# A change to a kernel

A Trainium2 kernel in raw Bass. Each change is traced through the code before it is run; then its result is given, and at the end why.

## The inputs

From the reference program:

~~~python
kernel_name = 'mk_gnn_resnorm_d2_gnn_r8_608ab7'
~~~

The reference program's inputs, by name, type and shape:

~~~text
x: float32 [1250, 512]
src: int32 [21250]
dst: int32 [21250]
edge_attr_128: float32 [21250, 128]
edge_attr_4: float32 [21250, 4]
edge_attr_8: float32 [21250, 8]
L0_gnn_W_up0: float32 [128, 128]
L0_gnn_W_up1: float32 [128, 128]
L0_gnn_W_mlp1: float32 [8, 64]
L0_gnn_W_mlp2: float32 [64, 64]
L0_gnn_W_mlp3: float32 [64, 64]
L0_gnn_W_mlp4: float32 [64, 512]
L0_gnn_W_out0: float32 [256, 128]
L0_gnn_W_out1: float32 [256, 128]
L1_gnn_We: float32 [3, 128, 512]
L1_gnn_be: float32 [3, 512]
L1_gnn_eps: float32 [3]
L1_gnn_W1: float32 [3, 512, 512]
L1_gnn_b1: float32 [3, 512]
L1_gnn_W2: float32 [3, 512, 512]
L1_gnn_b2: float32 [3, 512]
L1_gnn_gamma: float32 [3, 512]
L1_gnn_beta: float32 [3, 512]
L1_gnn_Wf: float32 [512, 512]
L1_gnn_bf: float32 [512]
~~~

## The kernel

This version passes the check below. Parts that the changes do not touch are left out, as marked.

~~~python
from contextlib import ExitStack
import concourse.bass as bass
from concourse import mybir
ALU = mybir.AluOpType
ACT = mybir.ActivationFunctionType
AX_X = mybir.AxisListType.X
F32 = mybir.dt.float32
F32R = mybir.dt.float32r
BF16 = mybir.dt.bfloat16
I32 = mybir.dt.int32
P = 128
QT = 4
RT = 3
QE = QT * P
SILU_2MOM = 1.679177
AVG_NEIGHBORS = 10.0
LN_EPS = 1e-5
RANGE_WORDS = 4
def build(nc, x, x_planes, src_t, dst_t, ea_t, ya, ef_t, W_up0, W_up1, W_m1, W_m2, W_m3, W_m4, W_out0, W_out1,
          We, We_next, be, be_next, eps, W1, b1, W2, b2, gamma, beta, Wf, bf, out):
    N, D = out.shape
    NT = x.shape[0] // P
    NP = NT * P
    ET = src_t.shape[1]
    NQ = ET // QT
    L = We.shape[0]
    MUL = W_up0.shape[0]
    HID = W_m2.shape[0]
    RB = W_m1.shape[0]
    FC = D // P
    PAIRS = NT // 2
    LAST_ROWS = N - (NT - 1) * P
    assert MUL == P and D == 512 and NT % 2 == 0 and 2 * HID == P and ea_t.shape[0] == P
    table_up = nc.dram_tensor("table_up", (NP, D), F32, kind="Internal").ap()
    table_h = nc.dram_tensor("table_h", (NP, D), F32, kind="Internal").ap()
    ea_parts = nc.dram_tensor("ea_parts", (ET, P, 2 * P), F32, kind="Internal").ap()
    with ExitStack() as ctx:
        def sb(name, shape, dt=F32):
            return ctx.enter_context(nc.sbuf_tensor(name, shape, dt))
        def sem(name):
            return ctx.enter_context(nc.semaphore(name))
        bank = [ctx.enter_context(nc.psum_tensor(f"bank{k}", [P, 512], F32)) for k in range(8)]
# ... lines 43 to 54 left out
        sums = sb("sums", [P, NT, 2 * D])
        idx = sb("idx", [P, QT], I32)
        gat = sb("gat", [P, QT, D])
        pre = sb("pre", [P, QT, D])
        e_parts = sb("e_parts", [P, QT, 2, D], F32R)
# ... lines 60 to 102 left out
        def carve(n):
            taken[0] += n
            return scratch[:, taken[0] - n:taken[0]]
# ... lines 106 to 115 left out
        s_blk, s_wb = sem("blocks_zeroed"), sem("block_weights_loaded")
        s_iota, s_const = sem("iota_made"), sem("consts_made")
        s_ind, s_cnt = sem("indicators_made"), sem("counts_made")
        s_d = sem("dve_chain")
# ... lines 120 to 127 left out
        s_tpw = sem("tpw_multiplied")
        s_g0 = [sem(f"first_gathered{j}") for j in range(QT)]
        s_idx0 = sem("first_idx_copied")
        s_msg, s_w2s, s_p2, s_dot = sem("messages_made"), sem("w2s_made"), sem("p2_made"), sem("dot_chain")
# ... lines 132 to 144 left out
        s_ea = [sem(f"ea_loaded{j}") for j in range(QT)]
        s_g1 = [sem(f"gathered{j}") for j in range(QT)]
        s_idx1 = sem("idx_copied")
        s_a, s_add, s_hi, s_lo, s_full = (sem("edge_multiplied"), sem("pre_made"), sem("e_hi_made"), sem("e_lo_made"),
# ... lines 149 to 161 left out
        block = ctx.enter_context(nc.Block())
        def node_range(eng, row, words):
            low = [0, 1, -L * NT * NQ, 0]
            high = [L * NT * NQ, L * NT * NQ, NQ, ET]
            return [eng.value_load(ranges[0:1, bass.ds(row * RANGE_WORDS + k, 1)], min_val=low[k], max_val=high[k])
                    for k in range(words)]
        def quad_of(step, off):
            return nc.s_assert_within(step + off, 0, NQ - 1,
                                      skip_runtime_bounds_check_because="the ranges are made of quads 0 .. NQ-1")
        def row_block(buffer, t, left):
            return buffer[:, bass.ds(t, 1), left:left + D].rearrange("p a n -> p (a n)")
        def rows_of(table, t):
            return table[bass.ds(t * P, P), :]
        @block.sync
        def _(sp):
# ... lines 177 to 192 left out
                sp.dma_start(wm2[g * HID:(g + 1) * HID, g * HID:(g + 1) * HID], W_m2).then_inc(s_wb, 16)
                sp.dma_start(wm3[g * HID:(g + 1) * HID, g * HID:(g + 1) * HID], W_m3).then_inc(s_wb, 16)
            sp.wait_ge(s_rng, 1)
            with sp.Fori(0, PAIRS) as i:
                for b in range(2):
                    start, end, off = node_range(sp, i * 2 + b, 3)
                    with sp.Fori(start, end) as step:
                        sp.wait_ge(s_mlp, step * 3 + 1)
                        sp.nop(nofuse=True)
                        sp.dma_start(ef_sb[:], ef_t[:, bass.ds(quad_of(step, off) * (QE // 2), QE // 2)]).then_inc(s_ef, 16)
                        sp.wait_ge(s_es_lo, step + 1)
                        sp.nop(nofuse=True)
                        sp.dma_start(ea_raw[:], ea_t[:, bass.ds(quad_of(step, off) * QE, QE)]).then_inc(s_er, 16)
            last_end = sp.value_load(ranges[0:1, (NT - 1) * RANGE_WORDS + 1:(NT - 1) * RANGE_WORDS + 2],
                                     min_val=1, max_val=L * NT * NQ)
            sp.wait_ge(s_mlp, last_end * 3 + 1)
            sp.nop(nofuse=True)
            sp.dma_start(ef_sb[:], ef_t[:, 0:QE // 2]).then_inc(s_ef, 16)
            with sp.Fori(0, PAIRS) as i:
                for b in range(2):
                    t = i * 2 + b
                    sp.wait_ge(s_h0, t + 1)
                    sp.nop(nofuse=True)
                    sp.dma_start(x_in[:, b, :], rows_of(x, t)).then_inc(s_x[b], 16)
                for b in range(2):
                    t = i * 2 + b
                    sp.wait_ge(s_rows0, t + 1)
                    sp.nop(nofuse=True)
                    sp.dma_start(rows_of(table_h, t), sums[:, bass.ds(t, 1), 0:D].rearrange("p a n -> p (a n)")).then_inc(s_tbl, 16)
            sp.wait_ge(s_esw, last_end * 16 + 16)
            sp.nop(nofuse=True)
            with sp.Fori(0, L) as l:
                with sp.Fori(0, PAIRS) as i:
                    for b in range(2):
                        start, end, off = node_range(sp, l * NT + i * 2 + b, 3)
                        with sp.Fori(start, end) as step:
                            for j in range(QT):
                                sp.wait_ge(s_a, (step + l) * QT + j + 1)
                                sp.nop(nofuse=True)
                                sp.dma_start(ea_slot[:, j, :].bitcast(F32), ea_parts[bass.ds(quad_of(step, off) * QT + j, 1), :, :]
                                             .rearrange("t p n -> p (t n)")).then_inc(s_ea[j], 16)
                done = sp.value_load(ranges[0:1, bass.ds((l * NT + NT - 1) * RANGE_WORDS + 1, 1)],
                                     min_val=1, max_val=L * NT * NQ)
                for j in range(QT):
                    sp.wait_ge(s_a, (done + l) * QT + j + 1)
                    sp.nop(nofuse=True)
                    sp.dma_start(ea_slot[:, j, :].bitcast(F32), ea_parts[j, :, :]).then_inc(s_ea[j], 16)
                sp.wait_ge(s_wsp, l * 2 + 2)
                sp.nop(nofuse=True)
                sp.dma_start(we_raw[:], We_next[bass.ds(l, 1), :, :].rearrange("a k n -> k (a n)")).then_inc(s_we, 16)
                with sp.Fori(0, NT) as t:
                    sp.wait_ge(s_rows, l * NT + t + 2)
                    sp.nop(nofuse=True)
                    sp.dma_start(rows_of(table_h, t), sums[:, bass.ds(t, 1), D:2 * D].rearrange("p a n -> p (a n)")).then_inc(s_tbl, 16)
            sp.dma_start(w1_sb[:], Wf.rearrange("(c p) n -> p c n", p=P)).then_inc(s_wf, 16)
            sp.dma_start(b1_bc[:], bf.partition_broadcast(P)).then_inc(s_wf, 16)
            with sp.Fori(0, NT - 1) as t:
                sp.wait_ge(s_frows, t + 3)
                sp.nop(nofuse=True)
                sp.dma_start(rows_of(out, t), sums[:, bass.ds(t, 1), 0:D].rearrange("p a n -> p (a n)")).then_inc(s_out, 16)
            sp.wait_ge(s_frows, NT + 2)
            sp.dma_start(out[(NT - 1) * P:N, :], sums[0:LAST_ROWS, NT - 1, 0:D]).then_inc(s_out, 16)
            sp.wait_ge(s_out, 16 * NT)
            sp.wait_ge(s_up_w, 32)
            sp.wait_ge(s_tbl, 16 * NT * (L + 1))
        @block.gpsimd
        def _(pool):
            nc.gpsimd.iota(iota_int, [[1, NP]], base=0, channel_multiplier=0).then_inc(s_iota, 1)
            nc.gpsimd.iota(q_int, [[0, NT], [1, NQ]], base=1, channel_multiplier=0).then_inc(s_iota, 1)
            nc.gpsimd.memset(ones[:], 1.0).then_inc(s_const, 1)
            nc.gpsimd.memset(zeros[:], 0.0).then_inc(s_const, 1)
            nc.gpsimd.memset(minus_half[:], -0.5).then_inc(s_const, 1)
            pool.wait_ge(s_const, 3)
            nc.gpsimd.affine_select(out=ident[:], in_=ones[:], compare_op=ALU.is_equal, fill=0.0, base=0,
                                    pattern=[[-1, P]], channel_multiplier=1).then_inc(s_const, 1)
            def gather_quad(table, column, count, freed, copied, landed):
                for j in range(0, QT, 2):
                    pool.wait_ge(freed, count * QT + j + 2)
                    nc.gpsimd.tensor_copy(idx[:, j:j + 2], src_idx[:, bass.ds(column + j, 2)]).then_inc(copied, 1)
                    pool.wait_ge(copied, count * (QT // 2) + j // 2 + 1)
                    pool.nop(nofuse=True)
                    for k in range(j, j + 2):
                        pool.indirect_dma_start(out=gat[:, k, :], out_offset=None, in_=table,
                                                in_offset=bass.IndirectOffsetOnAxis(ap=idx[:, k:k + 1], axis=0)
                                                ).then_inc(landed[k], 16)
            nc.gpsimd.memset(msg[:], 0.0).then_inc(s_msg, QT)
            nc.gpsimd.memset(e_full[:], 0.0).then_inc(s_full, 1)
            nc.gpsimd.memset(e_parts[:].rearrange("p a c n -> p (a c n)").bitcast(F32), 0.0).then_inc(s_mlo, QT)
            pool.wait_ge(s_rng, 1)
            pool.wait_ge(s_src, 16)
            pool.wait_ge(s_up_w, 32)
            with pool.Fori(0, PAIRS) as i:
                for b in range(2):
                    start, end, off = node_range(pool, i * 2 + b, 3)
                    with pool.Fori(start, end) as step:
                        gather_quad(table_up, quad_of(step, off) * QT, step, s_msg, s_idx0, s_g0)
            with pool.Fori(0, PAIRS) as i:
                for b in range(2):
                    pool.wait_ge(s_ln0, i * 2 + b + 1)
                    nc.gpsimd.tensor_tensor(rstd[:, b:b + 1], var_eps[:, b:b + 1], minus_half[:], ALU.pow).then_inc(s_rs0, 1)
            with pool.Fori(0, L) as l:
                pool.wait_ge(s_tbl, (l + 1) * (16 * NT))
                pool.nop(nofuse=True)
                with pool.Fori(0, PAIRS) as i:
                    for b in range(2):
                        start, end, off = node_range(pool, l * NT + i * 2 + b, 3)
                        with pool.Fori(start, end) as step:
                            gather_quad(table_h, quad_of(step, off) * QT, step, s_add, s_idx1, s_g1)
                with pool.Fori(0, PAIRS) as i:
                    for b in range(2):
                        pool.wait_ge(s_var, l * NT + i * 2 + b + 1)
                        nc.gpsimd.tensor_tensor(rstd[:, b:b + 1], var_eps[:, b:b + 1], minus_half[:], ALU.pow).then_inc(s_rs, 1)
            with pool.Fori(0, PAIRS) as i:
                for b in range(2):
                    pool.wait_ge(s_fvar, i * 2 + b + 3)
                    nc.gpsimd.tensor_tensor(rstd[:, b:b + 1], var_eps[:, b:b + 1], minus_half[:], ALU.pow).then_inc(s_frs, 1)
        @block.tensor
        def _(pe):
            def up_project(t):
                if t >= 4:
                    pe.wait_ge(s_up_ev, t - 3)
                for c in range(4):
                    last = nc.tensor.matmul(bank[4 + t % 4][:, c * P:(c + 1) * P], x_all[:, c, t * P:(t + 1) * P],
                                            wup[:, min(c, 1), :], start=True, stop=True)
                last.then_inc(s_up_mm, 1)
            pe.wait_ge(s_wu, 32)
            pe.wait_ge(s_xt[0], 16)
            for t in range(NT // 2):
                up_project(t)
            pe.wait_ge(s_ind, NT)
            pe.wait_ge(s_const, 4)
            for k in range(4):
                w = NT * ET // 4
                nc.tensor.matmul(bank[k][0:1, 0:w], ones[:, 0:1], ind_flat[:, k * w:(k + 1) * w],
                                 start=True, stop=True).then_inc(s_cnt, 1)
            pe.wait_ge(s_xt[1], 16)
            for t in range(NT // 2, NT):
                up_project(t)
            pe.wait_ge(s_w0, 16 * 6)
            def mlp(layer, at):
                if layer == 0:
                    pe.wait_ge(s_ef, at * 16 + 16)
                pe.wait_ge(s_silu, at * 3 + 3 + layer)
                w = (wm1, wm2, wm3)[layer]
                rhs = ef_sb[:] if layer == 0 else mlp_h[:, layer - 1, :]
                nc.tensor.matmul(bank[2 + layer % 2][:, 0:QE // 2], w[:], rhs, start=True, stop=True).then_inc(s_mlp, 1)
            def path_weights(step, j):
                g, half = j // 2, j % 2
                if j == 0:
                    pe.wait_ge(s_silu, step * 3 + 6)
                pe.wait_ge(s_msg, step * QT + j + 3)
                nc.tensor.matmul(bank[j % 2][:, :], mlp_h[g * HID:(g + 1) * HID, 2, half * P:(half + 1) * P],
                                 wm4[g * HID:(g + 1) * HID, :], start=True, stop=True).then_inc(s_tpw, 1)
            def visit_first(b, j, one_hots):
                h = one_hots[:, j, :]
                nc.tensor.matmul(bank[4 + 2 * b][:, :], h.bitcast(F32), msg[:, j, 0:D], start=False, stop=False)
                nc.tensor.matmul(bank[5 + 2 * b][:, :], h, e_parts[:, j, 1, :], start=False, stop=False)
                nc.tensor.matmul(bank[5 + 2 * b][:, :], h, e_parts[:, j, 0, :], start=False, stop=False).then_inc(s_b0, 1)
            def own_visit_first(b, j, step):
                pe.wait_ge(s_hot0, step * QT + j + 1)
                pe.wait_ge(s_mlo, step * QT + j + 1 + QT)
                visit_first(b, j, hot)
            def open_sums(banks):
                for k in banks:
                    nc.tensor.matmul(bank[k][:, :], zeros[:, 0:P], zeros[:, :], start=True, stop=False)
            def close_sums(banks, done):
                for k in banks:
                    last = nc.tensor.matmul(bank[k][:, :], zeros[:, 0:P], zeros[:, :], start=False, stop=True)
                last.then_inc(done, 1)
            pe.wait_ge(s_wb, 16 * 6)
# ... lines 363 to 368 left out
            with pe.Fori(0, PAIRS) as i:
                for b in range(2):
                    t = i * 2 + b
                    start, end = node_range(pe, t, 2)
                    pe.wait_ge(s_acc0, t + 1)
                    open_sums((4 + 2 * b, 5 + 2 * b))
# ... lines 375 to 391 left out
            def transpose_sums(t, b):
                pe.wait_ge(s_mi_a, t + 1)
                pe.wait_ge(s_mi_d, t + 1)
                for c in range(8):
                    last = nc.tensor.transpose(bank[2 * b + c // 4][:, (c % 4) * P:(c % 4 + 1) * P],
                                               m_in[:, b, c * P:(c + 1) * P], ident[:])
                last.then_inc(s_mtr, 1)
            def project(t, b):
                pe.wait_ge(s_mt_a, t + 1)
                pe.wait_ge(s_mt_d, t + 1)
                pe.wait_ge(s_h0, t + 1)
                pairs = [(0, 0, wo0, 0), (0, 1, wo0, 1)]
                for m in range(3):
                    pairs += [(1 + m, 2 + m, wo1, 0), (1 + m, 5 + m, wo1, 1)]
                for o, c, w, half in pairs:
                    last = nc.tensor.matmul(bank[4 + b][:, o * P:(o + 1) * P], m_t[:, b, c * P:(c + 1) * P],
                                            w[:, half, :], start=(half == 0), stop=(half == 1))
                last.then_inc(s_prj, 1)
# ... lines 410 to 416 left out
            for b in range(2):
                project(NT - 2 + b, b)
            def edge_products(at, count, j):
                pe.wait_ge(s_ea[j], count * 16 + 16)
                pe.wait_ge(s_add, at * QT + j + 1)
                for k, (a, w) in enumerate(((1, we_hi), (0, we_lo), (0, we_hi))):
                    last = nc.tensor.matmul(bank[j][:, :], ea_slot[:, j, a * P:(a + 1) * P], w[:],
                                            start=(k == 0), stop=(k == 2))
                last.then_inc(s_a, 1)
            def visit(b, j, step, one_hots):
                h = one_hots[:, j, :]
                if j < RT:
                    pe.wait_ge(s_lo, step * RT + j + 1)
                    nc.tensor.matmul(bank[4 + b][:, :], h, e_parts[:, j, 1, :], start=False, stop=False)
                    last = nc.tensor.matmul(bank[4 + b][:, :], h, e_parts[:, j, 0, :], start=False, stop=False)
                else:
                    pe.wait_ge(s_full, step + 1)
                    last = nc.tensor.matmul(bank[4 + b][:, :], h.bitcast(F32), e_full[:], start=False, stop=False)
                last.then_inc(s_b1, 1)
            def transposes(dst_bank, source, done):
                for c in range(FC):
                    last = nc.tensor.transpose(bank[dst_bank][:, c * P:(c + 1) * P], source[:, c * P:(c + 1) * P], ident[:])
                last.then_inc(done, 1)
            def dense(dst_bank, source_t, w, done):
                for c in range(FC):
                    last = nc.tensor.matmul(bank[dst_bank][:, :], source_t[:, c * P:(c + 1) * P], w[:, c, :],
                                            start=(c == 0), stop=(c == FC - 1))
                last.then_inc(done, 1)
            pe.wait_ge(s_h0, NT + 2)
            with pe.Fori(0, L) as l:
                pe.wait_ge(s_wsp, l * 2 + 2)
                pe.nop(nofuse=True)
                first_step = node_range(pe, l * NT, 1)[0]
                for j in range(QT):
                    edge_products(first_step, first_step + l, j)
                with pe.Fori(0, PAIRS) as i:
                    for b in range(2):
                        t = l * NT + i * 2 + b
                        start, end = node_range(pe, t, 2)
                        pe.wait_ge(s_acc1, t + 1)
                        open_sums((4 + b,))
# ... lines 458 to 466 left out
                pe.wait_ge(s_lw, l * (16 * 7) + 16 * 7)
                pe.nop(nofuse=True)
                def transpose_g(n, b):
                    pe.wait_ge(s_gi, n + 1)
                    transposes(b, g_in[:, b, :], s_gtr)
                def times_w1(n, b):
                    pe.wait_ge(s_gt, n + 1)
                    dense(2 + b, g_t[:, b, :], w1_sb, s_z1)
                def transpose_z(n, b):
                    pe.wait_ge(s_zi, n + 1)
                    transposes(4 + b, z_in[:, b, :], s_ztr)
                def times_w2(n, b):
                    pe.wait_ge(s_zt, n + 1)
                    pe.wait_ge(s_yb, n + 1)
                    dense(6 + b, z_t[:, b, :], w2_sb, s_z2)
# ... lines 482 to 497 left out
            def transpose_f(t, b):
                pe.wait_ge(s_fi, t + 1)
                transposes(b, g_in[:, b, :], s_ftr)
            def times_wf(t, b):
                pe.wait_ge(s_ft, t + 1)
                pe.wait_ge(s_fvar, t + 1)
                dense(2 + b, g_t[:, b, :], w1_sb, s_fm)
# ... lines 505 to 514 left out
        def _(act):
# ... lines 516 to 527 left out
            def silu(layer, at):
                act.wait_ge(s_mlp, at * 3 + 4 + layer)
                if layer == 2:
                    act.wait_ge(s_tpw, at * QT + QT)
                scale = float(RB) ** -0.5 if layer == 0 else SILU_2MOM * float(HID) ** -0.5
                nc.scalar.activation(mlp_h[:, layer, :], bank[2 + layer % 2][:, 0:QE // 2], ACT.Silu,
                                     scale=scale).then_inc(s_silu, 1)
            for layer in range(3):
                silu(layer, 0)
            with act.Fori(0, PAIRS) as i:
                for b in range(2):
                    t = i * 2 + b
                    start, end, off = node_range(act, t, 3)
                    with act.Fori(start, end) as step:
                        for j in range(QT):
                            act.wait_ge(s_w2s, step * QT + j + 1)
                            act.wait_ge(s_b0, (step + t) * QT + j + 1 + 2 * QT)
                            for m in range(3):
                                last = nc.scalar.mul(msg[:, j, (2 + m) * P:(3 + m) * P], w2s[:, j, :],
                                                     y_attr[:, bass.ds(quad_of(step, off) * QT + j, 1), 1 + m:2 + m]
                                                     .rearrange("p a c -> p (a c)"))
                            last.then_inc(s_p2, 1)
# ... lines 550 to 559 left out
                        act.wait_ge(s_es_lo, step + 2)
                        act.nop(nofuse=True)
                        act.dma_start(ea_parts[bass.ds(quad_of(step, off) * QT, QT), :, :].rearrange("t p n -> p t n"),
                                      ea_split.bitcast(F32).rearrange("p (t n) -> p t n", t=QT)).then_inc(s_esw, 16)
                    act.wait_ge(s_closed0, t + 1)
                    for c in range(2):
                        last = nc.scalar.copy(sums[:, bass.ds(t, 1), c * D:(c + 1) * D].rearrange("p a n -> p (a n)"),
                                              bank[4 + 2 * b + c][:, :])
                    last.then_inc(s_acc0, 1)
            def copy_sums(t, b):
                act.wait_ge(s_mtr, t + 1)
                nc.scalar.copy(m_in[:, b, 0:D], sums[:, bass.ds(t, 1), 0:D].rearrange("p a n -> p (a n)")).then_inc(s_mi_a, 1)
            def save_sums_t(t, b):
                act.wait_ge(s_mtr, t + 3)
                act.wait_ge(s_prj, t + 1)
                nc.scalar.copy(m_t[:, b, 0:D], bank[2 * b][:, :]).then_inc(s_mt_a, 1)
            def keep_first(t, b):
                act.wait_ge(s_h0, t + 3)
                nc.scalar.copy(h_first[:, bass.ds(t, 1), :], h_now[:, bass.ds(t, 1), :]).then_inc(s_h0c, 1)
            act.wait_ge(s_acc0, NT + 2)
            copy_sums(0, 0)
# ... lines 581 to 592 left out
            with act.Fori(0, L) as l:
                act.wait_ge(s_rows, l * NT + 1)
                act.nop(nofuse=True)
                act.dma_start(w1_sb[:], W1[bass.ds(l, 1), :, :].rearrange("a (c p) n -> p (a c) n", p=P)).then_inc(s_lw, 16)
                act.dma_start(w2_sb[:], W2[bass.ds(l, 1), :, :].rearrange("a (c p) n -> p (a c) n", p=P)).then_inc(s_lw, 16)
                for tile, rows in ((b1_bc, b1), (b2_bc, b2), (gamma_bc, gamma), (beta_bc, beta), (be_bc, be_next)):
                    act.dma_start(tile[:], rows[bass.ds(l, 1), :].rearrange("a n -> (a n)").partition_broadcast(P)).then_inc(s_lw, 16)
                with act.Fori(0, PAIRS) as i:
                    for b in range(2):
                        t = l * NT + i * 2 + b
                        start, end = node_range(act, t, 2)
                        with act.Fori(start, end) as step:
                            for j in range(QT):
# ... lines 606 to 611 left out
                        act.wait_ge(s_closed1, t + 1)
                        nc.scalar.copy(sums[:, bass.ds(i * 2 + b, 1), 0:D].rearrange("p a n -> p (a n)"),
                                       bank[4 + b][:, :]).then_inc(s_acc1, 1)
                def save_g_t(n, b):
                    act.wait_ge(s_gtr, n + 3)
                    act.wait_ge(s_z1, n + 1)
                    nc.scalar.copy(g_t[:, b, :], bank[b][:, :]).then_inc(s_gt, 1)
                def save_z_t(n, b):
                    act.wait_ge(s_ztr, n + 3)
                    act.wait_ge(s_z2, n + 1)
                    nc.scalar.activation(z_t[:, b, :], bank[4 + b][:, :], ACT.Relu).then_inc(s_zt, 1)
                def relu_y(n, b):
                    act.wait_ge(s_yb, n + 3)
                    nc.scalar.activation(y_buf[:, b, :], y_buf[:, b, :], ACT.Relu).then_inc(s_yr, 1)
# ... lines 626 to 636 left out
            def copy_f(t, b):
                act.wait_ge(s_rows, t + ((L - 1) * NT + 2))
                act.wait_ge(s_ftr, t + 1)
                nc.scalar.copy(g_in[:, b, :], h_now[:, bass.ds(t, 1), :].rearrange("p a n -> p (a n)")).then_inc(s_fi, 1)
            def save_f_t(t, b):
                act.wait_ge(s_ftr, t + 3)
                act.wait_ge(s_fm, t + 1)
                nc.scalar.copy(g_t[:, b, :], bank[b][:, :]).then_inc(s_ft, 1)
# ... lines 645 to 654 left out
        def _(dve):
            chain = [0]
            def link(ins):
                chain[0] += 1
                ins.then_inc(s_d, 1)
                dve.wait_ge(s_d, chain[0])
            V = nc.vector
# ... lines 662 to 671 left out
            link(V.tensor_copy(dst_f[:], dst_int[:]))
            link(V.tensor_scalar(tile_int, dst_int[:, 0:ET], P.bit_length() - 1, None, ALU.arith_shift_right))
            link(V.tensor_copy(tile_f, tile_int))
            for t in range(NT):
                V.tensor_scalar(ind[:, t, :], tile_f, float(t), None, ALU.is_equal).then_inc(s_ind, 1)
            for k in range(4):
                w = NT * ET // 4
                dve.wait_ge(s_cnt, k + 1)
                link(V.tensor_reduce(cnt[0:1, k * w // QT:(k + 1) * w // QT],
                                     bank[k][0:1, 0:w].rearrange("p (q j) -> p q j", j=QT), AX_X, ALU.add))
            (has, first, last, lo, hi, carry, flag, gt, start, count, cum, end, off, ccol, keep, cum1, prev, tmp, hn, ln) = \
                [rv[0:1, k, :] for k in range(20)]
            held = cnt.rearrange("p (t q) -> p t q", t=NT)
            link(V.tensor_scalar(held, held, 1.0, None, ALU.min))
            link(V.tensor_reduce(has, held, AX_X, ALU.max))
            link(V.tensor_tensor(cand, held, q_up, ALU.mult))
            link(V.tensor_reduce(last, cand, AX_X, ALU.max))
            link(V.tensor_scalar(last, last, -1.0, None, ALU.add))
            link(V.tensor_scalar(q_up, q_up, -1.0, float(NQ + 1), ALU.mult, ALU.add))
            link(V.tensor_tensor(cand, held, q_up, ALU.mult))
            link(V.tensor_reduce(first, cand, AX_X, ALU.max))
            link(V.tensor_scalar(first, first, -1.0, float(NQ), ALU.mult, ALU.add))
            link(V.tensor_scalar(keep, has, -1.0, 1.0, ALU.mult, ALU.add))
            link(V.tensor_tensor(hn, has, last, ALU.mult))
            link(V.tensor_tensor_scan(hi, keep, hn, 0.0, ALU.mult, ALU.add))
            link(V.memset(carry, 0.0))
            link(V.tensor_copy(carry[:, 1:NT], hi[:, 0:NT - 1]))
            link(V.tensor_tensor(ln, has, first, ALU.mult))
            link(V.tensor_tensor(tmp, keep, carry, ALU.mult))
            link(V.tensor_tensor(lo, ln, tmp, ALU.add))
            link(V.tensor_tensor(flag, lo, carry, ALU.is_equal))
            link(V.tensor_tensor(gt, hi, carry, ALU.is_gt))
            link(V.tensor_tensor(flag, flag, gt, ALU.mult))
            link(V.memset(flag[:, 0:1], 0.0))
            link(V.tensor_tensor(start, lo, flag, ALU.add))
            link(V.tensor_tensor(count, hi, start, ALU.subtract))
            link(V.tensor_scalar(count, count, 1.0, None, ALU.add))
            link(V.memset(keep, 1.0))
            link(V.tensor_tensor_scan(end, keep, count, 0.0, ALU.mult, ALU.add))
            link(V.tensor_tensor(cum, end, count, ALU.subtract))
            link(V.tensor_scalar(ccol, carry, float(QT), float(-ET), ALU.mult, ALU.add))
            link(V.tensor_tensor(ccol, ccol, flag, ALU.mult))
            link(V.tensor_scalar(ccol, ccol, float(ET), None, ALU.add))
            for l in range(L):
                if l:
                    link(V.tensor_scalar(cum, cum, end_total, None, ALU.add))
                    link(V.tensor_scalar(end, end, end_total, None, ALU.add))
                else:
                    end_total = prev[:, 0:1]
                    link(V.tensor_copy(end_total, end[:, NT - 1:NT]))
                link(V.tensor_copy(r_f[:, l, :, 0], cum))
                link(V.tensor_copy(r_f[:, l, :, 1], end))
                link(V.tensor_tensor(r_f[:, l, :, 2], start, cum, ALU.subtract))
                link(V.tensor_copy(r_f[:, l, :, 3], ccol))
            V.tensor_copy(ranges[:], r_f[:].rearrange("p l t k -> p (l t k)")).then_inc(s_rng, 1)
            dve.wait_ge(s_y, 16)
            link(V.tensor_scalar(y_attr[:], y_attr[:], SILU_2MOM * float(HID) ** -0.5, None, ALU.mult))
            dve.wait_ge(s_w0, 16 * 6)
            link(V.tensor_scalar(wo0[:, 1, :], wo0[:, 1, :], 3.0 ** -0.5, None, ALU.mult))
            link(V.tensor_scalar(eps_bc[:], eps_bc[:], 1.0, None, ALU.add))
            def one_hot(target, column, t, done):
                V.tensor_scalar(target, node_iota[:, bass.ds(t * P, P)], dst_f[:, bass.ds(column, 1)], None,
                                ALU.is_equal).then_inc(done, 1)
            dve.wait_ge(s_rng, 1)
            with dve.Fori(0, PAIRS) as i:
                for b in range(2):
                    t = i * 2 + b
                    start, end, off, carried = node_range(dve, t, 4)
                    for j in range(QT):
                        dve.wait_ge(s_b0, (start + t) * QT + j + 1)
                        one_hot(hot_c[:, j, :], carried + j, t, s_hotc0)
                    with dve.Fori(start, end) as step:
                        def low_part(j):
                            dve.wait_ge(s_mhi, step * QT + j + 1)
                            V.tensor_tensor(e_parts[:, j, 1, :], msg[:, j, D:2 * D], e_parts[:, j, 0, :].bitcast(F32),
                                            ALU.subtract).then_inc(s_mlo, 1)
                        for j in range(QT):
                            tile = step * QT + j
                            column = quad_of(step, off) * QT + j
                            y = [y_attr[:, bass.ds(column, 1), k:k + 1].rearrange("p a c -> p (a c)") for k in range(4)]
                            s = [gat[:, j, k * P:(k + 1) * P] for k in range(4)]
                            w = [bank[j % 2][:, k * P:(k + 1) * P] for k in range(4)]
                            dot_j = dot[:, j, :]
                            dve.wait_ge(s_g0[j], step * 16 + 16)
                            V.tensor_scalar(dot_j, s[1], y[1], None, ALU.mult).then_inc(s_dot, 1)
                            dve.wait_ge(s_tpw, tile + 1 + QT)
                            dve.wait_ge(s_p2, tile + 1)
                            V.tensor_tensor(w2s[:, j, :], w[1], s[0], ALU.mult).then_inc(s_w2s, 1)
                            dve.wait_ge(s_dot, tile * 3 + 1)
                            V.scalar_tensor_tensor(dot_j, s[2], y[2], dot_j, ALU.mult, ALU.add).then_inc(s_dot, 1)
                            dve.wait_ge(s_b0, (step + t) * QT + j + 1 + 2 * QT)
                            one_hot(hot[:, j, :], column, t, s_hot0)
                            V.scalar_tensor_tensor(msg[:, j, 0:P], w[0], y[0], s[0], ALU.mult, ALU.mult)
                            dve.wait_ge(s_dot, tile * 3 + 2)
                            V.scalar_tensor_tensor(dot_j, s[3], y[3], dot_j, ALU.mult, ALU.add).then_inc(s_dot, 1)
                            V.scalar_tensor_tensor(msg[:, j, 5 * P:8 * P].rearrange("p (m u) -> p m u", m=3),
                                                   w[2].unsqueeze(1).to_broadcast([P, 3, P]), y[0],
                                                   gat[:, j, P:4 * P].rearrange("p (m u) -> p m u", m=3),
                                                   ALU.mult, ALU.mult)
                            dve.wait_ge(s_dot, tile * 3 + 3)
                            V.tensor_tensor(msg[:, j, P:2 * P], w[3], dot_j, ALU.mult).then_inc(s_msg, 1)
                            if j >= 1:
                                low_part(j - 1)
                        parts = ea_split.rearrange("p (t c n) -> p t c n", t=QT, c=2)
                        dve.wait_ge(s_es_hi, step + 1)
                        V.tensor_tensor(parts[:, :, 1, :], ea_raw.rearrange("p (t n) -> p t n", t=QT),
                                        parts[:, :, 0, :].bitcast(F32), ALU.subtract).then_inc(s_es_lo, 1)
                        low_part(QT - 1)
            def row_stats(b, source, counter, base, var_done):
                V.bn_stats(stats[:, b, :], source).then_inc(counter, 1)
                dve.wait_ge(counter, base + 1)
                dve.nop(nofuse=True)
                V.bn_aggr(mean_var[:, b, :], stats[:, b, :]).then_inc(counter, 1)
                dve.wait_ge(counter, base + 2)
                V.tensor_scalar(var_eps[:, b:b + 1], mean_var[:, b, 1:2], LN_EPS, None, ALU.add).then_inc(var_done, 1)
            def copy_sums(t, b):
                dve.wait_ge(s_mtr, t + 1)
                V.tensor_copy(m_in[:, b, D:2 * D], sums[:, bass.ds(t, 1), D:2 * D].rearrange("p a n -> p (a n)")).then_inc(s_mi_d, 1)
            def save_sums_t(t, b):
                dve.wait_ge(s_mtr, t + 3)
                dve.wait_ge(s_prj, t + 1)
                V.tensor_copy(m_t[:, b, D:2 * D], bank[2 * b + 1][:, :]).then_inc(s_mt_d, 1)
            def finish_first(t, b):
                scale = (2.0 * MUL) ** -0.5 / AVG_NEIGHBORS
                dve.wait_ge(s_prj, t + 3)
                dve.wait_ge(s_x[b], (t - b) * 8 + 16)
                V.scalar_tensor_tensor(y_buf[:, b, 0:P], bank[4 + b][:, 0:P], scale, x_in[:, b, 0:P],
                                       ALU.mult, ALU.add).then_inc(s_n0, 1)
                V.scalar_tensor_tensor(y_buf[:, b, P:D].rearrange("p (v m) -> p m v", m=3),
                                       bank[4 + b][:, P:D].rearrange("p (m v) -> p m v", m=3), scale,
                                       x_in[:, b, P:D].rearrange("p (v m) -> p m v", m=3),
                                       ALU.mult, ALU.add).then_inc(s_n0, 1)
                dve.wait_ge(s_n0, t * 4 + 2)
                row_stats(b, y_buf[:, b, :], s_n0, t * 4 + 2, s_ln0)
                now = h_now[:, bass.ds(t, 1), :].rearrange("p a n -> p (a n)")
                dve.wait_ge(s_rs0, t + 1)
                V.tensor_scalar(now, y_buf[:, b, :], mean_var[:, b, 0:1], rstd[:, b:b + 1],
                                ALU.subtract, ALU.mult).then_inc(s_h0, 1)
                dve.wait_ge(s_h0, t + 3)
                dve.wait_ge(s_mi_a, t + 1)
                V.tensor_tensor(sums[:, bass.ds(t, 1), 0:D].rearrange("p a n -> p (a n)"), now, be_bc[:],
                                ALU.add).then_inc(s_rows0, 1)
            dve.wait_ge(s_acc0, NT + 2)
            copy_sums(0, 0)
            copy_sums(1, 1)
            save_sums_t(0, 0)
            with dve.Fori(0, PAIRS - 1) as i:
                for b in range(2):
                    t = i * 2 + b
                    save_sums_t(t + 1, 1 - b)
                    copy_sums(t + 2, b)
                    finish_first(t, b)
            save_sums_t(NT - 1, 1)
            for b in range(2):
                finish_first(NT - 2 + b, b)
            def split_we():
                V.tensor_copy(we_hi[:], we_raw[:]).then_inc(s_wsp, 1)
                dve.wait_ge(s_wsp, wsp_wait)
                V.tensor_tensor(we_lo[:], we_raw[:], we_hi[:].bitcast(F32), ALU.subtract).then_inc(s_wsp, 1)
            wsp_wait = 1
            dve.wait_ge(s_we, 16)
            split_we()
            with dve.Fori(0, L) as l:
                with dve.Fori(0, PAIRS) as i:
                    for b in range(2):
                        node_tile = i * 2 + b
                        t = l * NT + node_tile
                        start, end, off, carried = node_range(dve, t, 4)
                        for j in range(QT):
                            dve.wait_ge(s_b1, (start + t) * QT + j + 1)
                            one_hot(hot_c[:, j, :], carried + j, node_tile, s_hotc1)
                        with dve.Fori(start, end) as step:
                            def low_part(j):
                                dve.wait_ge(s_hi, step * RT + j + 1)
                                V.scalar_tensor_tensor(e_parts[:, j, 1, :], pre[:, j, :], 0.0,
                                                       e_parts[:, j, 0, :].bitcast(F32), ALU.max,
                                                       ALU.subtract).then_inc(s_lo, 1)
                            for j in range(QT):
                                dve.wait_ge(s_g1[j], step * 16 + 16)
                                dve.wait_ge(s_a, (step + l) * QT + j + 1 + QT)
                                if j >= RT:
                                    dve.wait_ge(s_full, step + 1)
                                else:
                                    dve.wait_ge(s_lo, step * RT + j + 1)
                                V.tensor_tensor(pre[:, j, :], bank[j][:, :], gat[:, j, :], ALU.add).then_inc(s_add, 1)
                                dve.wait_ge(s_b1, (step + t) * QT + j + 1 + 2 * QT)
                                one_hot(hot[:, j, :], quad_of(step, off) * QT + j, node_tile, s_hot1)
                                if j >= 1:
                                    low_part(j - 1)
                dve.wait_ge(s_we, l * 16 + 32)
                dve.wait_ge(s_acc1, l * NT + NT + 2)
                wsp_wait = l * 2 + 3
                split_we()
                def make_g(t, b):
                    n = l * NT + t
                    dve.wait_ge(s_gtr, n + 1)
                    V.scalar_tensor_tensor(g_in[:, b, :], row_block(h_now, t, 0), eps_bc[:, bass.ds(l, 1)],
                                           row_block(sums, t, 0), ALU.mult, ALU.add).then_inc(s_gi, 1)
                def make_z(t, b):
                    n = l * NT + t
                    dve.wait_ge(s_z1, n + 3)
                    dve.wait_ge(s_ztr, n + 1)
                    V.tensor_tensor(z_in[:, b, :], bank[2 + b][:, :], b1_bc[:], ALU.add).then_inc(s_zi, 1)
                def finish(t, b):
                    n = l * NT + t
                    y = y_buf[:, b, :]
                    dve.wait_ge(s_z2, n + 3)
                    V.tensor_tensor(y, bank[6 + b][:, :], b2_bc[:], ALU.add).then_inc(s_yb, 1)
                    dve.wait_ge(s_yr, n + 1)
                    row_stats(b, y, s_n1, n * 4, s_var)
                    V.scalar_tensor_tensor(y, y, mean_var[:, b, 0:1], gamma_bc[:], ALU.subtract, ALU.mult).then_inc(s_n1, 1)
                    dve.wait_ge(s_n1, n * 4 + 3)
                    dve.wait_ge(s_rs, n + 1)
                    V.scalar_tensor_tensor(row_block(h_now, t, 0), y, rstd[:, b:b + 1], beta_bc[:],
                                           ALU.mult, ALU.add).then_inc(s_n1, 1)
                    dve.wait_ge(s_n1, n * 4 + 4)
                    V.tensor_tensor(row_block(sums, t, D), row_block(h_now, t, 0), be_bc[:], ALU.add).then_inc(s_rows, 1)
                dve.wait_ge(s_lw, l * (16 * 7) + 16 * 7)
                for b in range(2):
                    make_g(b, b)
                make_z(0, 0)
                with dve.Fori(0, PAIRS - 1) as i:
                    for b in range(2):
                        t = i * 2 + b
                        make_z(t + 1, 1 - b)
                        make_g(t + 2, b)
                        finish(t, b)
                make_z(NT - 1, 1)
                for b in range(2):
                    finish(NT - 2 + b, b)
            def finish_out(t, b):
                y = y_buf[:, b, :]
                dve.wait_ge(s_fm, t + 3)
                dve.wait_ge(s_frows, t + 1)
                V.tensor_tensor(y, bank[2 + b][:, :], b1_bc[:], ALU.add).then_inc(s_fn, 1)
                dve.wait_ge(s_fn, t * 4 + 1)
                V.tensor_tensor(y, y, row_block(h_first, t, 0), ALU.add).then_inc(s_fn, 1)
                dve.wait_ge(s_fn, t * 4 + 2)
                row_stats(b, y, s_fn, t * 4 + 2, s_fvar)
                dve.wait_ge(s_frs, t + 1)
                V.tensor_scalar(row_block(sums, t, 0), y, mean_var[:, b, 0:1], rstd[:, b:b + 1],
                                ALU.subtract, ALU.mult).then_inc(s_frows, 1)
            dve.wait_ge(s_wf, 32)
            with dve.Fori(0, PAIRS) as i:
                for b in range(2):
                    finish_out(i * 2 + b, b)
def kernel(x, src, dst, edge_attr_128, edge_attr_4, edge_attr_8, L0_gnn_W_up0, L0_gnn_W_up1, L0_gnn_W_mlp1,
           L0_gnn_W_mlp2, L0_gnn_W_mlp3, L0_gnn_W_mlp4, L0_gnn_W_out0, L0_gnn_W_out1, L1_gnn_We, L1_gnn_be, L1_gnn_eps,
           L1_gnn_W1, L1_gnn_b1, L1_gnn_W2, L1_gnn_b2, L1_gnn_gamma, L1_gnn_beta, L1_gnn_Wf, L1_gnn_bf):
    import numpy as np
    import concourse.bacc as bacc
    from concourse.bass_utils import run_bass_kernel_spmd as run
    x, src, dst = np.asarray(x), np.asarray(src), np.asarray(dst)
    ea, y4, ef = np.asarray(edge_attr_128), np.asarray(edge_attr_4), np.asarray(edge_attr_8)
    n, d = x.shape
    e = src.shape[0]
# ... lines 928 to 934 left out
    arrays = {
# ... lines 936 to 943 left out
        "W_m3": L0_gnn_W_mlp3, "W_m4": L0_gnn_W_mlp4, "W_out0": L0_gnn_W_out0, "W_out1": L0_gnn_W_out1,
        "We": L1_gnn_We, "We_next": np.roll(np.asarray(L1_gnn_We), -1, axis=0), "be": L1_gnn_be, "be_next": np.roll(np.asarray(L1_gnn_be), -1, axis=0), "eps": L1_gnn_eps,
        "W1": L1_gnn_W1, "b1": L1_gnn_b1, "W2": L1_gnn_W2, "b2": L1_gnn_b2, "gamma": L1_gnn_gamma,
        "beta": L1_gnn_beta, "Wf": L1_gnn_Wf, "bf": L1_gnn_bf,
# ... lines 948 to 950 left out
    args = [nc.dram_tensor(k, v.shape, mybir.dt.from_np(v.dtype), kind="ExternalInput").ap() for k, v in arrays.items()]
    out = nc.dram_tensor("out_0", (n, d), F32, kind="ExternalOutput").ap()
# ... lines 953 to 956 left out
~~~

## The check

Each version is built for the chip and then run in the instruction-level simulator with its race detector on. The run must end, and the outputs must be finite and agree with the reference within bounds. A version can fail by a data race, a semaphore race, a deadlock, NaN or inf, wrong values, a read of memory that it has not written, or a refusal by the build. The simulator fills memory that was never written with NaN and refuses most reads of bytes that still belong to an earlier tile.

## Change 1, to the kernel above

~~~diff
--- before.py
+++ after.py
@@ -267,14 +267,25 @@
                                     pattern=[[-1, P]], channel_multiplier=1).then_inc(s_const, 1)
             def gather_quad(table, column, count, freed, copied, landed):
                 for j in range(0, QT, 2):
-                    pool.wait_ge(freed, count * QT + j + 2)
+                    for k in range(j, j + 2):
+                        pool.wait_ge(landed[k], count * 16 + 16)
                     nc.gpsimd.tensor_copy(idx[:, j:j + 2], src_idx[:, bass.ds(column + j, 2)]).then_inc(copied, 1)
                     pool.wait_ge(copied, count * (QT // 2) + j // 2 + 1)
-                    pool.nop(nofuse=True)
                     for k in range(j, j + 2):
+                        pool.wait_ge(freed, count * QT + k + 1)
+                        pool.nop(nofuse=True)
                         pool.indirect_dma_start(out=gat[:, k, :], out_offset=None, in_=table,
                                                 in_offset=bass.IndirectOffsetOnAxis(ap=idx[:, k:k + 1], axis=0)
                                                 ).then_inc(landed[k], 16)
+            nc.gpsimd.memset(idx[:], 0).then_inc(s_const, 1)
+            pool.wait_ge(s_const, 5)
+            for landed in (s_g0, s_g1):
+                for k in range(QT):
+                    if landed is s_g1:
+                        pool.wait_ge(s_g0[k], 16)
+                    pool.indirect_dma_start(out=gat[:, k, :], out_offset=None, in_=x,
+                                            in_offset=bass.IndirectOffsetOnAxis(ap=idx[:, k:k + 1], axis=0)
+                                            ).then_inc(landed[k], 16)
             nc.gpsimd.memset(msg[:], 0.0).then_inc(s_msg, QT)
             nc.gpsimd.memset(e_full[:], 0.0).then_inc(s_full, 1)
             nc.gpsimd.memset(e_parts[:].rearrange("p a c n -> p (a c n)").bitcast(F32), 0.0).then_inc(s_mlo, QT)
@@ -752,7 +763,7 @@
                             s = [gat[:, j, k * P:(k + 1) * P] for k in range(4)]
                             w = [bank[j % 2][:, k * P:(k + 1) * P] for k in range(4)]
                             dot_j = dot[:, j, :]
-                            dve.wait_ge(s_g0[j], step * 16 + 16)
+                            dve.wait_ge(s_g0[j], step * 16 + 32)
                             V.tensor_scalar(dot_j, s[1], y[1], None, ALU.mult).then_inc(s_dot, 1)
                             dve.wait_ge(s_tpw, tile + 1 + QT)
                             dve.wait_ge(s_p2, tile + 1)
@@ -837,6 +848,7 @@
                         node_tile = i * 2 + b
                         t = l * NT + node_tile
                         start, end, off, carried = node_range(dve, t, 4)
+                        _ = node_range(dve, t, 4)
                         for j in range(QT):
                             dve.wait_ge(s_b1, (start + t) * QT + j + 1)
                             one_hot(hot_c[:, j, :], carried + j, node_tile, s_hotc1)
@@ -847,7 +859,7 @@
                                                        e_parts[:, j, 0, :].bitcast(F32), ALU.max,
                                                        ALU.subtract).then_inc(s_lo, 1)
                             for j in range(QT):
-                                dve.wait_ge(s_g1[j], step * 16 + 16)
+                                dve.wait_ge(s_g1[j], step * 16 + 32)
                                 dve.wait_ge(s_a, (step + l) * QT + j + 1 + QT)
                                 if j >= RT:
                                     dve.wait_ge(s_full, step + 1)
~~~

### Trace

1. Hunk by hunk.
- Hunk 1a, `gather_quad`: the wait on `freed` before the idx copy becomes waits on `landed[k]`. The `freed` wait and the nop move inside the per-k loop. Touched: `idx`, `gat`, `s_msg`/`s_add`, `s_idx0`/`s_idx1`, `s_g0`/`s_g1`.
- Hunk 1b, Pool prologue: `idx` is zeroed (`s_const` becomes 5), then eight priming gathers read row 0 of `x` into `gat[:, k, :]`, four on `s_g0` and four on `s_g1`.
- Hunk 2: the DVE first-pass wait on `s_g0[j]` becomes `step * 16 + 32`.
- Hunk 3: a second `node_range(dve, t, 4)` whose result is dropped.
- Hunk 4: the DVE second-pass wait on `s_g1[j]` becomes `step * 16 + 32`.

2. Counts of `landed`. The priming gather brings `s_g0[k]` to 16. At count 0 Pool waits for 16, issues, and the semaphore goes to 32. DVE at step 0 waits for 32. At step 5 Pool waits for 96, which is one priming plus five real gathers, and DVE waits for 112. At the last step S-1 these are 16S and 16S+16. Each gather on a slot waits for the full count of the slot's previous one on the same semaphore, so no two in flight share a semaphore. The same arithmetic holds for `s_g1`, whose step runs on across layers from 0 (`cum` and `end` grow by `end_total`). The counts agree.

3. Is the new, smaller `freed` value enough for slot k? In the first pass, `msg` zeroing gives `s_msg` = 4. Tile (count-1)*4+k makes it 4+(count-1)*4+k+1 = count*4+k+1, exactly the new wait. At count 1, k 0 that is 5, reached by tile 0's last instruction, `V.tensor_tensor(msg[:, j, P:2 * P], w[3], dot_j, ALU.mult).then_inc(s_msg, 1)`. The earlier DVE reads of `gat[:, 0, :]` sit before it on a strict FIFO engine. In the second pass `s_add` is incremented by the very add that reads `gat[:, j, :]`. The starting amount of `s_add` is on lines left out; PE's `pe.wait_ge(s_add, at * QT + j + 1)` at step 0 needs an initial credit too. The slot is free when overwritten by its own pass's next gather.

4. Can the new waits lock? Pool at count c, pair 0 needs the landings of its own earlier gathers, which need nothing more, then `s_msg` of tile (c-1)*4. That tile needs gathers of step c-1, issued already. The `msg` zeroing that gives the first credit is after the priming gathers, which wait only for `s_const` and `s_g0`. No cycle appears.

5. `s_const`. The three memsets make 3, `affine_select` 4, the idx memset 5. Could PE's `pe.wait_ge(s_const, 4)` be met by the idx memset ahead of `affine_select`? Both are Pool instructions in one FIFO, and the Trainium skill's GPSIMD page says an instruction completes only when all eight cores are done with it. A core reaches its share of the memset only after its share of `affine_select`, so the fourth count belongs to `affine_select`. That closes.

6. Operands of the priming gathers. `x` has NP rows, and `rows_of(x, t)` fills `x_in[:, b, :]`, of which columns 0:D are used. `idx` is I32 zero, so row 0 is in range. `pool.wait_ge(s_const, 5)` orders the idx memset before the DMAs. `idx` itself is written before any read. A static wait straight before a DMA also occurs at `sp.wait_ge(s_frows, NT + 2)`, and the register-valued waits in `gather_quad` still have a nop before their DMA.

7. The two priming rounds against each other. For k = 0 the second round has `pool.wait_ge(s_g0[k], 16)` before it writes `gat[:, 0, :]`, so the second write follows the first. But who waits for the second round, on `s_g1`, before the first pass begins? The Pool lines that follow are the three memsets, then `pool.wait_ge(s_rng, 1)`, `pool.wait_ge(s_src, 16)` and `pool.wait_ge(s_up_w, 32)`. None is `s_g1`. `s_rng` comes from the DVE range work. The names of the other two point to the src load and the up-table writes, and their increments are not printed; the priming gathers increment only `s_g0` and `s_g1`, so these waits do not count them.

8. First trip of the first pass, count 0, j 0. Here `landed` is `s_g0`, so `pool.wait_ge(landed[k], count * 16 + 16)` asks for `s_g0[0]` and `s_g0[1]` at 16. Both were satisfied by round one, and were already waited for in the prologue. Then `nc.gpsimd.tensor_copy(idx[:, j:j + 2], ...)` overwrites the offsets that the `s_g1` priming gathers use. After `s_idx0` reaches 1 and `s_msg` is at least 1 (it is 4), Pool issues the real gather of `table_up` into `gat[:, 0, :]`, while the `s_g1[0]` priming gather into the same bytes has not been waited for.

9. Does anything order these two writes? Both go through the Pool queue. The Trainium skill's DMA page says that two DMAs through the same engine and queue are not ordered in their writes, that nothing orders DMAs across the sixteen engines, and that the completion semaphore is the ordering available. So the queue does not close it. DVE's `dve.wait_ge(s_g0[j], step * 16 + 32)` does not order these two writes either. The first wait on `s_g1` anywhere printed is in the second pass, after `s_tbl`. The unordered pair exists for all four slots.

10. Would time hide it? The up projection and range work are long, and the priming would usually have landed by then, with row 0 of `x` gone under the real gather. Values would then be right. A detector that goes by ordering still sees two accesses to `gat` with no path between them.

11. First to second pass. At count 0 of the second pass Pool waits `s_g1[k]` >= 16, which says nothing of the last first-pass gathers. `pool.wait_ge(s_tbl, (l + 1) * (16 * NT))` closes that: the `table_h` rows depend on the finished first-pass sums, and so on every DVE read of `gat`.

12. Hunk 3 loads four more registers from `ranges` on DVE after `dve.wait_ge(s_rng, 1)`. It reads only, and the results are unused. Register room cannot be counted from the printed lines.

13. Weighing. Counts, slot reuse and progress hold. The fault is the unawaited `s_g1` priming round: its writes to `gat` (and use of `idx`) are unordered with the first pass's copy and gathers. It is met at step 0, on every schedule as a missing order, and values would probably be right. The forecast is a data race; the remaining doubt is whether the detector takes one Pool queue as ordered.

Verdict before the run: it fails with a data race (chance of passing: 19 in 100).

### Result

The version failed with a data race.

~~~text
RaceCondition: Single-core race (core 0)
WRITE(idx) without proper synchronization with prior op READ(idx) that updates gathered0 to 16, but this WRITE only waited on gathered0 >= 0.
Prior Instruction I-668 :  PL DMACopy out=[dt.float32@gat_set:[[2048, 128], [1, 512]]] in=[dt.float32@in_x_set:[[512, 1280], [1, 512]], dt.int32@idx_set:[[4, 128], [1, 1]], R[Pool_last_index_666]] queue=qPoolDynamic mode=Copy oob_is_err=True cce_op=AluOpType.bypass single_packet=False ant_dge_precooked=False  update:S[gathered0]+=16
Current Instruction I-750 :  PL TensorCopy out=[dt.int32@idx_set:[[4, 128], [1, 2]]] in=[dt.int32@src_idx_set:R[Pool_tmp_757][[168, 128], [1, 2]]]  update:S[first_idx_copied]++1
~~~

## Trying a fix

Step 8 found it. `s_g1` is named `gathered{j}`, so `gathered0` is `s_g1[0]`: I-668 is its priming gather, reading `idx`, and I-750 is the first-pass copy, ordered only by `s_g0`. Pool must wait for all four `s_g1` landings before that pass.

~~~diff
--- before.py
+++ after.py
@@ -293,4 +293,6 @@
             pool.wait_ge(s_src, 16)
             pool.wait_ge(s_up_w, 32)
+            for k in range(QT):
+                pool.wait_ge(s_g1[k], 16)
             with pool.Fori(0, PAIRS) as i:
                 for b in range(2):
~~~

Each `s_g1[k]` reaches 16 from its priming gather alone, so the four waits order all its reads of `idx` and writes of `gat` before the first copy and gather. The counts stay as they are, and no lock arises, since those gathers need only `s_const` and `s_g0`. The crossing into the second pass still rests on `s_tbl`, as in the passing kernel. A fault hidden behind this early one is the remaining risk, and a modest one. Chance of passing: 87 in 100.

The patched version passed the check.

The patched version passed in the simulator and was not run on a chip. The patch cures the fault: each second-round priming read of `idx` and write of `gat` is awaited before the first pass. It keeps the whole change and gives up only that round's overlap with the first pass. Slots 2 and 3 are awaited sooner than the `j` = 2 copy needs. No hunk was tested alone, so none is proven by itself.

## Why change 1 failed

A write to bytes that an earlier DMA reads or writes must be ordered after that DMA's completion, for instance by a wait on its semaphore in the same engine or in a chain that leads to the write. The issuing queue does not give that order. Only within one queue of one DMA engine does a later packet's write come after an earlier packet's read, and a DMA's packets may be spread over several engines.

The passing kernel had no priming gathers. Within a pass, an `idx` rewrite there waited for `freed`, and past its starting credit DVE raised that only after waiting for the gathers' landing.

A chip has the hazard too. The priming and real gathers write the same `gat` bytes, and no completion wait orders the two writes. The long setup may usually hide it; not run.

The trace in hindsight. Step 8 decided it, and step 9's `gat` overlap has the same missing wait, which the patched version supplies. The result settles part of step 13's doubt: the checker does not take the Pool queue as order between a DMA's read and a later Pool `tensor_copy`'s write. The patched version's pass also shows no fault in the simulator from the counts of step 2, the progress of step 4 or the four extra loads of step 12. Steps 3 and 7 rested in part on left-out lines (the initial credit of `s_add`; the increments of `s_src` and `s_up_w`).

To carry over. When priming DMAs are added on several semaphores over shared buffers, check for each semaphore that a wait on it, directly or through a chain of waits, stands before the next writer of the offsets and the destination. A wait on another round's semaphore covers it only if that round's increment is itself ordered after the landing.
